# A change to a kernel

A Trainium2 kernel in raw Bass. Each change is traced through the code before it is run; then its result is given, and at the end why.

## The inputs

From the reference program:

~~~python
kernel_name = 'mk_lm_tower_d1_tok_ids768_r4_a3f2ce'
~~~

The reference program's inputs, by name, type and shape:

~~~text
x: int32 [8, 256]
L0_tok_emb: float32 [8000, 192]
L0_tok_Wq: float32 [64, 192]
L0_tok_bq: float32 [192]
L0_tok_Wk: float32 [64, 192]
L0_tok_bk: float32 [192]
L0_tok_Wv: float32 [64, 192]
L0_tok_bv: float32 [192]
L0_tok_Wf: float32 [192, 192]
L0_tok_bf: float32 [192]
L0_tok_g1: float32 [192]
L0_tok_b1: float32 [192]
L0_tok_g2: float32 [192]
L0_tok_b2: float32 [192]
L0_attn_Wq: float32 [192, 192]
L0_attn_Wk: float32 [192, 192]
L0_attn_Wv: float32 [192, 192]
L0_attn_Wo: float32 [192, 192]
L0_attn_proj: float32 [64, 16]
L0_ffn_ln1_g: float32 [192]
L0_ffn_ln1_b: float32 [192]
L0_ffn_qkv_w: float32 [192, 576]
L0_ffn_qkv_b: float32 [576]
L0_ffn_proj_w: float32 [192, 192]
L0_ffn_proj_b: float32 [192]
L0_ffn_ln2_g: float32 [192]
L0_ffn_ln2_b: float32 [192]
L0_ffn_gate_w: float32 [192, 8]
L0_ffn_w1: float32 [8, 192, 768]
L0_ffn_b1: float32 [8, 768]
L0_ffn_w2: float32 [8, 768, 192]
L0_ffn_b2: float32 [8, 192]
~~~

## The kernel

This version passes the check below. Parts that the changes do not touch are left out, as marked.

~~~python
from contextlib import ExitStack
import numpy as np
import concourse.bass as bass
from concourse import mybir
F32 = mybir.dt.float32
BF16 = mybir.dt.bfloat16
I32 = mybir.dt.int32
ALU = mybir.AluOpType
ACT = mybir.ActivationFunctionType
AX = mybir.AxisListType.X
B, S, D, V = 8, 256, 192, 8000
T = B * S
H, HD = 12, 16
G, J = 3, 4
DC = D // 3
C1 = D - 128
M = 64
E, HID = 8, 768
HT = HID // 128
NT = T // 128
QT_ = S // 128
CH = 512
NCH = T // CH
TK = 2
TILES = TK * NT + E - 1
UN = 6
TURNS = (TILES - TILES % UN) // UN
ROW = D + 2
LAYERS = 2
LAYER_LINKS = 90
STEPS = B * G
BN_EPS, LN_EPS, RF_EPS = 1e-5, 1e-5, 1e-4
class Chain:
    def __init__(self, eng, sem):
        self.eng, self.sem, self.base, self.k = eng, sem, 0, 0
    def put(self, ins):
        ins.then_inc(self.sem, 1)
        self.k += 1
    def wait(self):
        self.eng.wait_ge(self.sem, self.base + self.k)
    def link(self, ins):
        self.put(ins)
        self.wait()
    def enter(self, i, per):
        saved = self.base, self.k
        self.base, self.k = i * per + self.base + self.k, 0
        return saved, per
    def leave(self, mark, turns):
        (base, k), per = mark
        assert self.k == per, (self.k, per)
        self.base, self.k = base, k + turns * per
def build(nc, a, out):
    with ExitStack() as ctx:
        def sb(name, shape, dt=F32):
            return ctx.enter_context(nc.sbuf_tensor(name, shape, dt))
        def sem(name):
            return ctx.enter_context(nc.semaphore(name))
        PS = ctx.enter_context(nc.psum_tensor("PS", [128, 8, CH], F32))
# ... lines 59 to 63 left out
        upper = sb("upper", [128, 128])
        ones = sb("ones", [128, 128])
        token_no = sb("token_no", [128, NT], I32)
        marks = sb("marks", [128, NT + TILES])
# ... lines 68 to 104 left out
        w2_s = sb("w2_s", [128, E, HT, D])
# ... lines 106 to 121 left out
        def carve(n, dt=F32):
            flat = w2_s[:].rearrange("p e t d -> p (e t d)")[:, carved[0]:carved[0] + n]
            carved[0] += n
            assert carved[0] <= E * HT * D
            return flat if dt == F32 else flat.bitcast(dt)
        QT = carve(3 * S).rearrange("p (k q) -> p k q", k=3)
        QTb = carve(S, BF16).rearrange("p (k q) -> p k q", k=2)
        KM = carve(3 * J * S).rearrange("p (k j q) -> p k j q", k=3, j=J)
        KMb = carve(J * S, BF16).rearrange("p (k j q) -> p k j q", k=2, j=J)
        VA = carve(2 * QT_ * G * J * 32).rearrange("p (k t g j d) -> p k t g j d", k=2, t=QT_, g=G, j=J)
        rmax = carve(QT_ * J * 16, BF16).rearrange("p (t j d) -> p t j d", t=QT_, j=J)
        FW = QT_ * H * M
        early = w1_1_all[:].rearrange("p e n -> p (e n)")
        P = early[:, 0:8 * QT_ * S].rearrange("p (n j t q) -> p n j t q", n=4, j=2, t=QT_)
        KP, QP = (early[:, n * FW:(n + 1) * FW].rearrange("p (t h m) -> p t h m", t=QT_, h=H) for n in range(2))
        QPT = early[:, 2 * FW:3 * FW].rearrange("p (q t n) -> p q t n", t=QT_, n=128)
        QK = early[:, 3 * FW:4 * FW].rearrange("p (g k q) -> p g k q", g=G, k=2)
# ... lines 139 to 143 left out
        HB = sb("HB", [128, 2 * HT * CH])
# ... lines 145 to 148 left out
        SQ = carve(G * 2 * S).rearrange("p (g k q) -> p g k q", g=G, k=2)
        VB = carve(QT_ * D).rearrange("p (t d) -> p t d", t=QT_)
# ... lines 151 to 154 left out
        CTX = carve(2 * H * HD).rearrange("p (n h d) -> p n h d", h=2, d=HD)
# ... lines 156 to 159 left out
        CT = HB[:, 6 * S:6 * S + 384]
# ... lines 161 to 164 left out
        def area(t, at, *dims):
            n = int(np.prod(dims))
            names = " ".join(f"d{k}" for k in range(len(dims)))
            return t[:, at:at + n].rearrange(f"p ({names}) -> p {names}", **{f"d{k}": v for k, v in enumerate(dims)})
        XR = area(HB, 0, NT, ROW)
        RUN = NT * ROW
# ... lines 171 to 180 left out
        XT = area(xT0, 2 * HID, 2, 2, 128)
        XL = area(HB, RUN + 2 * HID, UN, ROW)
        HD_ = area(nT0, 0, 2, HT, 128)
        YS = area(nT0, 2 * HID, 2, D)
        B1S = sb("B1S", [128, 2, HT])
        slots_d = nc.dram_tensor("slots_d", (TILES * 128, ROW), F32).ap()
        sums_d = nc.dram_tensor("sums_d", (T + 128, D), F32).ap()
        names = """idx_in const_in tok_in weights_in moe_in pad_done out_done
            idx_ready dve_set pool_set pool_turn dve_step emb_sum emb_ps emb_ev h_ready
            in_ready proj_ps v_ps qkv_ev v_ev cast_done smax_ps smax_red mT_ps aug_done st_ps p_ready av_ps av_ev regrouped o_done
            bn_var bn_root bn1_done ffn_ps lnm_ps ln_cent ln_sq lnv_ps ln_root ln_inv ln_all ln_norm ln_aff
            rf_v rf_vev rf_qk rf_qkev rf_diag rf_dgT_ev rf_dgT rf_diagev rf_dd rf_fmax rf_stT rf_std rf_stb rf_stbev
# ... lines 193 to 201 left out
        consts = [(ident, a["c_ident"]), (head_half, a["c_head_half"]),
                  (pos, a["c_pos"].rearrange("(t p) d -> p t d", p=128)), (expert_no, a["c_expert_no"]),
                  (upper, a["c_upper"]), (ones, a["c_ones"]), (token_no, a["c_token_no"]), (marks, a["c_marks"]),
                  (quarter, a["c_quarter"]), (regroup, a["c_regroup"])]
        pads = []
        def by_head(w):
            return w.rearrange("c (g j d) -> c g j d", g=G, j=J)
# ... lines 209 to 219 left out
        def bias_cols(t, v):
            return [(t[32 * j:32 * j + HD, :], v.rearrange("(g j d) -> j d g", g=G, j=J)[j]) for j in range(J)]
# ... lines 222 to 225 left out
        def row(v):
            return v.rearrange("(a d) -> a d", a=1)
        def cols(t, k, v):
            return [(t[:, k, 0:1], v[0:128].rearrange("(p a) -> p a", a=1)),
                    (t[0:C1, k, 1:2], v[128:D].rearrange("(p a) -> p a", a=1))]
# ... lines 231 to 250 left out
        TOK_ZEROED = 3
        DVE_SETS = len(zeroed) + 2
        MEMSETS = 9
        TOK_IN = 16 * (len(tok_plain) + len(tok_heads))
        WEIGHTS_IN = 16 * (len(plain) + len(heads))
        @block.sync
        def _(sp):
# ... lines 258 to 260 left out
            sp.dma_start(tok_kb[:], a["c_kones"]).then_inc(s["pad_done"], 16)
            sp.dma_start(ff_kb[:], a["c_kones"]).then_inc(s["pad_done"], 16)
            for dst, src in tok_plain:
                sp.dma_start(dst, src).then_inc(s["tok_in"], 16)
            sp.wait_ge(s["pad_done"], 32)
            sp.wait_ge(s["dve_set"], TOK_ZEROED)
            for dst, src in tok_heads:
                sp.dma_start(dst, src).then_inc(s["tok_in"], 16)
            for dst, src in plain:
                sp.dma_start(dst, src).then_inc(s["weights_in"], 16)
            sp.wait_ge(s["dve_set"], len(zeroed))
            for dst, src in heads:
                sp.dma_start(dst, src).then_inc(s["weights_in"], 16)
            for dst, src in moe:
                sp.dma_start(dst, src).then_inc(s["moe_in"], 16)
            sp.dma_start(slots_d.rearrange("(n p) c -> p n c", p=128),
                         a["c_empty"][:, None, :].broadcast_to([128, TILES, ROW])).then_inc(s["fill_done"], 16)
            sp.dma_start(sums_d[T:], a["c_empty"][:, 0:D]).then_inc(s["fill_done"], 16)
            sp.wait_ge(s["o_done"], (LAYERS + 1) * STEPS)
            for dst, src in late:
                sp.dma_start(dst, src).then_inc(s["moe_in"], 16)
            sp.wait_ge(s["sum_ev"], NT)
            sp.dma_start(sums_d[0:T].rearrange("(t p) d -> p t d", p=128), rows[:]).then_inc(s["sums_in"], 16)
            sp.wait_ge(s["fill_done"], 32)
            sp.wait_ge(s["scatter_a"], 16 * NT)
            sp.wait_ge(s["scatter_b"], 16 * NT)
            def load(n, c):
                sp.dma_start(XL[:, c, :], slots_d[bass.ds(n * 128, 128), :]).then_inc(tile_in[c], 16)
            for c in range(UN):
                load(c, c)
            with sp.Fori(0, TURNS - 1) as i:
                for c in range(UN):
                    sp.wait_ge(s["y_free"], i * UN + (c + 3))
                    load(i * UN + (c + UN), c)
            for n in range(UN * TURNS, TILES):
                sp.wait_ge(s["y_free"], n - UN + 3)
                load(n, n % UN)
            sp.wait_ge(s["y_added"], 16 * TILES)
            sp.dma_start(out.rearrange("b s d -> (b s) d"), sums_d[0:T]).then_inc(s["out_done"], 16)
            sp.wait_ge(s["out_done"], 16)
        @block.gpsimd
        def _(pool):
            sets = ((mean_w[:], 1.0 / D), (ones12[:], 1.0), (eps_t[:], BN_EPS), (VA, 1.0), (rmax, 0.0), (CTX, 0.0),
                    (KM, 0.0), (bn_g[64:, :, 1:2], 0.0), (bn_b[64:, :, 1:2], 0.0))
            assert len(sets) == MEMSETS
            for k, (t, v) in enumerate(sets):
                if k == MEMSETS - 3:
                    pool.wait_ge(s["idx_ready"], 1)
                    for n in range(NT):
                        pool.indirect_dma_start(rows[:, n, :], None, a["L0_tok_emb"],
                                                bass.IndirectOffsetOnAxis(ap=idx_a[:, n:n + 1], axis=0))\
                            .then_inc(rows_in[n // QT_], 16)
                if k:
                    pool.wait_ge(s["pool_set"], k)
                nc.gpsimd.memset(t, v).then_inc(s["pool_set"], 1)
            pool.wait_ge(s["pool_set"], MEMSETS)
            def then(value, name):
                pool.wait_ge(s[name], value)
                pool.sem_inc(s["pool_turn"], 1)
            def copy_in(src0, src1, b, slot):
                cols = bass.ds(b * S, S)
                nc.gpsimd.tensor_copy(in0[:, slot, :], src0[:, cols]).then_inc(s["in_ready"], 1)
                nc.gpsimd.tensor_copy(in1[:, slot, :], src1[:, cols]).then_inc(s["in_ready"], 1)
            def attention(src0, src1, s0):
                def turn(c, i):
                    then(5 * s0 + 30 * i + (5 * c + 1), "qkv_ev")
                    nc.gpsimd.tensor_copy(QTb[:, c % 2, :], QT[:, c % 3, :]).then_inc(s["cast_done"], 1)
                    then(5 * s0 + 30 * i + (5 * c + 5), "qkv_ev")
                    nc.gpsimd.tensor_copy(KMb[:, c % 2], KM[:, c % 3]).then_inc(s["cast_done"], 1)
                    if c % G == 0 and c // G + 1 < B:
                        copy_in(src0, src1, 2 * i + c // G + 1, (c // G + 1) % 2)
                for c in range(3):
                    turn(c, 0)
                with pool.Fori(0, 3) as i:
                    for c in range(3, 9):
                        turn(c, i)
                for c in range(21, STEPS):
                    turn(c, 0)
            with pool.Fori(0, LAYERS) as l:
                then(l * (2 * NCH) + 2 * NCH, "h_ready")
                attention(hT0, hT1, l * STEPS)
            pool.wait_ge(s["ln_norm"], 2 * NCH)
            pool.sem_inc(s["rf_done"], 1)
            def rf_add(b):
                for k, (x, n) in enumerate(((hT0, 128), (hT1, C1))):
                    dst = x[0:n, bass.ds(b * S, S)]
                    nc.gpsimd.tensor_tensor(dst, dst, yT[0:n, S * k:S * k + S], ALU.add).then_inc(s["rf_done"], 1)
            copy_in(nT0, nT1, 0, 0)
            pool.wait_ge(s["rf_v"], 1)
            copy_in(nT0, nT1, 1, 0)
            with pool.Fori(0, B - 2) as b:
                then(b + 2, "rf_v")
                copy_in(nT0, nT1, b + 2, 0)
                then(b * 2 + 3, "rf_yev")
                rf_add(b)
            for b in (B - 2, B - 1):
                pool.wait_ge(s["rf_yev"], b * 2 + 3)
                rf_add(b)
            pool.wait_ge(s["ln_aff"], 2 * NCH)
            attention(nT0, nT1, LAYERS * STEPS)
            pool.wait_ge(s["fill_done"], 32)
            pool.wait_ge(s["slots_done"], 1)
            for k in range(TK):
                pool.wait_ge(s["meta_done"], k + 1)
                for t in range(NT):
                    if k == 0:
                        pool.wait_ge(s["xr_ev"], t + 1)
                    pool.indirect_dma_start(slots_d, bass.IndirectOffsetOnAxis(ap=slot[:, k, t:t + 1], axis=0),
                                            XR[:, t, :], None).then_inc(s["scatter_b" if k else "scatter_a"], 16)
            pool.wait_ge(s["sums_in"], 16)
            def add_tile(n, c):
                then(n + 3, "y_scaled")
                pool.indirect_dma_start(sums_d, bass.IndirectOffsetOnAxis(ap=XL[:, c, D:D + 1].bitcast(I32), axis=0),
                                        YS[:, c % 2, :], None, compute_op=ALU.add).then_inc(s["y_added"], 16)
                pool.wait_ge(s["y_added"], n * 16 + 16)
                pool.sem_inc(s["y_free"], 1)
            pool.sem_inc(s["y_free"], 2)
            with pool.Fori(0, TURNS) as i:
                for c in range(UN):
                    add_tile(i * UN + c, c)
            for n in range(UN * TURNS, TILES):
                add_tile(n, n % UN)
        @block.tensor
        def _(pe):
            pe.sem_inc(s["y_ps"], 2)
            pe.wait_ge(s["const_in"], 16 * len(consts))
            for b in range(B):
                pe.wait_ge(s["emb_sum"], b + 1)
                if b >= 4:
                    pe.wait_ge(s["emb_ev"], 2 * (b - 3))
                for t in range(QT_):
                    pe.transpose(PS[:, 2 * (b % 4), 128 * t:128 * t + 128], rows[:, QT_ * b + t, 0:128], ident[:])
                    last = pe.transpose(PS[0:C1, 2 * (b % 4) + 1, 128 * t:128 * t + 128], rows[:, QT_ * b + t, 128:D],
                                        ident[:])
                last.then_inc(s["emb_ps"], 1)
            def proj(c, step, wq, wk, batch2):
                g, pb = c % G, (c // G) % 2
                if c % G == 0:
                    pe.wait_ge(s["in_ready"], batch2)
                if c > 0:
                    pe.wait_ge(s["qkv_ev"], 5 * step)
                ins = (in0[:, pb, :], in1[:, pb, :])
                for w, lo in ((wq, 0), (wk, S)):
                    for n, (wt, ch) in enumerate(w):
                        last = pe.matmul(PS[:, 6, lo:lo + S], wt[:, g].rearrange("c j d -> c (j d)"),
                                  ins[ch][0:wt.shape[0]], start=n == 0, stop=n == len(w) - 1)
                last.then_inc(s["proj_ps"], 1)
            def proj_v(c, step, wv):
                pb = (c // G) % 2
                ins = (in0[:, pb, :], in1[:, pb, :])
                if c > 0:
                    pe.wait_ge(s["smax_red"], 4 * step)
                for t in range(QT_):
                    for n, (wt, ch) in enumerate(wv):
                        last = pe.matmul(PS[:, 5, D * t:D * t + D], ins[ch][0:wt.shape[0], 128 * t:128 * t + 128],
                                         wt[:], start=n == 0, stop=n == len(wv) - 1)
                last.then_inc(s["v_ps"], 1)
            def smax(c, step, batch, half):
                p = c % 2
                if half == 0:
                    pe.wait_ge(s["cast_done"], 2 * (step + 1))
                for j in (2 * half, 2 * half + 1):
                    if j == 0 and c > 0:
                        pe.wait_ge(s["aug_done"], step)
                    if j == 1 and c % G == 0:
                        pe.wait_ge(s["v_ev"], batch)
                    if j >= 2:
                        pe.wait_ge(s["smax_red"], 4 * step + j - 1)
                    for t in range(QT_):
                        last = pe.matmul(PS[:, 4 + j % 2, S * t:S * t + S],
                                         QTb[:, p, 128 * t:128 * t + 128], KMb[:, p, j, :], start=True, stop=True)
                    last.then_inc(s["smax_ps"], 1)
            def turn_max(c, step):
                pe.wait_ge(s["smax_red"], 4 * (step + 1))
                for t in range(QT_):
                    last = pe.transpose(PS[:, 4, :].bitcast(BF16)[:, 128 * t:128 * t + 128],
                                        rmax[:, t].rearrange("p j d -> p (j d)"), ident_b[:])
                last.then_inc(s["mT_ps"], 1)
            def scores(c, step, h):
                if c > 0:
                    pe.wait_ge(s["p_ready"], 2 * step + h - 1)
                if h == 0:
                    pe.wait_ge(s["aug_done"], step + 1)
                for t in range(QT_):
                    for j in (2 * h, 2 * h + 1):
                        last = pe.matmul(PS[:, j, S * t:S * t + S], KM[:, c % 3, j, 128 * t:128 * t + 128],
                                         QT[:, c % 3, :], start=True, stop=True)
                last.then_inc(s["st_ps"], 1)
            def weigh(c, step, batch):
                if c > 0:
                    pe.wait_ge(s["o_done"], step)
                pe.wait_ge(s["p_ready"], 2 * (step + 1))
                pe.wait_ge(s["v_ev"], batch)
                for t in range(QT_):
                    for j in range(J):
                        last = pe.matmul(PS[32 * j:32 * j + 32, 7, 0:S], VA[:, (c // G) % 2, t, c % G, j, :],
                                         P[:, 2 * (c % 2) + j // 2, j % 2, t, :], start=t == 0, stop=t == QT_ - 1,
                                         skip_group_check=True)
                last.then_inc(s["av_ps"], 1)
            def group(step):
                pe.wait_ge(s["av_ev"], step + 1)
                pe.matmul(PS[:, 7, S:2 * S], regroup, av, start=True, stop=True).then_inc(s["regrouped"], 1)
            def attention(s0, b0, v0, wq, wk, wv):
                def pj(c, i):
                    proj(c, s0 + 6 * i + c, wq, wk, 2 * (b0 + 2 * i + c // G + 1))
                def turn(c, i):
                    step = s0 + 6 * i + c
                    n1, w1 = (c + 1, step + 1, v0 + 2 * i + ((c + 1) // G + 1)), (c - 1, step - 1, v0 + 2 * i + ((c - 1) // G + 1))
                    scores(c, step, 0)
                    if c + 1 < STEPS:
                        smax(*n1, 0)
                    if c + 2 < STEPS:
                        pj(c + 2, i)
                    scores(c, step, 1)
                    if c + 1 < STEPS:
                        smax(*n1, 1)
                    if c > 0:
                        weigh(*w1)
                    if c + 1 < STEPS:
                        turn_max(c + 1, step + 1)
                    if c > 0:
                        group(step - 1)
                    if c + 2 < STEPS and (c + 2) % G == 0:
                        proj_v(c + 2, step + 2, wv)
                pj(0, 0)
                proj_v(0, s0, wv)
                pj(1, 0)
                smax(0, s0, v0 + 1, 0)
                smax(0, s0, v0 + 1, 1)
                turn_max(0, s0)
                for c in range(3):
                    turn(c, 0)
                with pe.Fori(0, 3) as i:
                    for c in range(3, 9):
                        turn(c, i)
                for c in range(21, STEPS):
                    turn(c, 0)
                weigh(STEPS - 1, s0 + STEPS - 1, v0 + B)
                group(s0 + STEPS - 1)
            def linear(w0, w1, x0, x1, done, ready=None):
                for c in range(NCH):
                    cs = slice(CH * c, CH * c + CH)
                    if ready:
                        pe.wait_ge(s[ready[0]], ready[1] + 2 * (c + 1))
                    for k, (lo, n) in enumerate(((0, 128), (128, C1))):
                        pe.matmul(PS[0:n, 2 * c + k, :], w0[:, lo:lo + n], x0[:, cs], start=True, stop=False)
                        pe.matmul(PS[0:n, 2 * c + k, :], w1[:, lo:lo + n], x1[:, cs], start=False, stop=True)\
                          .then_inc(s[done], 1)
            def layer_norm(x0, x1, n, src_ready=None):
                def spread(c):
                    pe.wait_ge(s["ln_inv"], n * NCH + c + 1)
                    for q in range(4):
                        last = pe.matmul(PS[:, 4 + c, 128 * q:128 * q + 128], quarter[:, q], rstd[:, c, :], start=True, stop=True)
                    last.then_inc(s["ln_all"], 1)
                def means(c):
                    cs = slice(CH * c, CH * c + CH)
                    if src_ready:
                        name, at, per = src_ready
                        pe.wait_ge(s[name], at + per * c)
                    pe.matmul(PS[:, c, :], mean_w[:], x0[:, cs], start=True, stop=False)
                    pe.matmul(PS[:, c, :], mean_w[0:C1, :], x1[0:C1, cs], start=False, stop=True).then_inc(s["lnm_ps"], 1)
                def variances(c):
                    pe.wait_ge(s["ln_sq"], 2 * (n * NCH + c + 1))
                    for k, rows_k in enumerate((128, C1)):
                        for q in range(4):
                            last = pe.matmul(PS[32 * q:32 * q + 32, 4 + c, 0:128], mean_w[0:rows_k, 0:32],
                                             sq[0:rows_k, c % 2, k, 128 * q:128 * q + 128], start=k == 0, stop=k == 1,
                                             skip_group_check=True)
                    last.then_inc(s["lnv_ps"], 1)
                means(0)
                means(1)
                means(2)
                variances(0)
                means(3)
                variances(1)
                spread(0)
                variances(2)
                spread(1)
                variances(3)
                spread(2)
                spread(3)
            pe.wait_ge(s["tok_in"], TOK_IN)
            pe.wait_ge(s["dve_set"], DVE_SETS)
            pe.wait_ge(s["pool_set"], MEMSETS)
            with pe.Fori(0, LAYERS) as l:
                attention(l * STEPS, l * B, l * B, [(tok_wq, 0)], [(tok_wk, 0)], [(tok_wv, 1)])
                linear(tok_wf0, tok_wf1, hT0, hT1, "ffn_ps", ("bn1_done", l * (2 * NCH)))
            pe.wait_ge(s["weights_in"], WEIGHTS_IN)
            layer_norm(hT0, hT1, 0, ("h_ready", LAYERS * 2 * NCH + 2, 2))
            IN0 = 2 * B * LAYERS
            PAIRS = H // 2
            def rf_proj_qk(b, g, bank):
                for k, (wa, wb) in enumerate(((rf_wq0, rf_wq1), (rf_wk0, rf_wk1))):
                    pe.matmul(PS[:, bank, S * k:S * k + S], wa[:, g].rearrange("c j d -> c (j d)"), in0[:, 0, :],
                              start=True, stop=False)
                    last = pe.matmul(PS[:, bank, S * k:S * k + S], wb[:, g].rearrange("c j d -> c (j d)"),
                                     in1[0:C1, 0, :], start=False, stop=True)
                last.then_inc(s["rf_qk"], 1)
            def rf_values():
                for t in range(QT_):
                    ts = slice(128 * t, 128 * t + 128)
                    pe.matmul(PS[:, 7, D * t:D * t + D], in0[:, 0, ts], rf_wv0[:], start=True, stop=False)
                    last = pe.matmul(PS[:, 7, D * t:D * t + D], in1[0:C1, 0, ts], rf_wv1[:], start=False, stop=True)
                last.then_inc(s["rf_v"], 1)
            def rf_squares():
                for g in range(G):
                    last = pe.matmul(PS[32 * g:32 * g + 32, 6, :], head_half[:], SQ[:, g].rearrange("p k q -> p (k q)"),
                                     start=True, stop=True, skip_group_check=True)
                last.then_inc(s["rf_diag"], 1)
            def rf_turn_squares(b):
                pe.wait_ge(s["rf_dgT_ev"], b + 1)
                for n in range(2 * QT_):
                    last = pe.transpose(PS[:, 4, 96 * n:96 * n + 96], diagT[:, 128 * n:128 * n + 128], ident[0:96, 0:96])
                last.then_inc(s["rf_dgT"], 1)
            def rf_features(k):
                for t in range(QT_):
                    for g in range(G):
                        blk = G * t + g
                        last = pe.matmul(PS[:, 3 * (1 - k) + blk // 2, S * (blk % 2):S * (blk % 2) + S],
                                         QK[:, g, k, 128 * t:128 * t + 128], rf_proj[:].rearrange("p j m -> p (j m)"),
                                         start=True, stop=True)
                last.then_inc(s["rf_dd"], 1)
            def rf_turn(b, more):
# ... lines 584 to 601 left out
                for blk in range(2 * PAIRS // 4):
                    for t, k in [(t, k) for t in range(QT_) for k in range(4)]:
                        n, p, r = 4 * blk + k, (4 * blk + k) % PAIRS, 32 * k
                        last = pe.matmul(PS[r:r + 32, 6, 128 * blk:128 * blk + 128],
                                         VB[:, t, 32 * p:32 * p + 32] if n < PAIRS else ones[:, 0:32],
                                         KP[:, t, 2 * p:2 * p + 2, :].rearrange("p h m -> p (h m)"),
                                         start=t == 0, stop=t == QT_ - 1, skip_group_check=True)
# ... lines 609 to 661 left out
            pe.wait_ge(s["ln_aff"], 2 * NCH)
            attention(LAYERS * STEPS, B * LAYERS + B, B * LAYERS, [(ff_wq0, 0), (ff_wq1, 1)], [(ff_wk0, 0), (ff_wk1, 1)],
                      [(ff_wv0, 0), (ff_wv1, 1)])
            pe.wait_ge(s["o_done"], (LAYERS + 1) * STEPS)
            linear(ff_wp0, ff_wp1, oT0, oT1, "xp_ps")
            layer_norm(xT0, xT1, 3, ("x2_done", 2, 2))
# ... lines 668 to 677 left out
            def turn_x(t):
                if t >= 2:
                    pe.wait_ge(s["xr_ev"], t - 1)
                pe.transpose(PS[:, 5 + t % 2, 0:128], nT0[:, 128 * t:128 * t + 128], ident[:])
                pe.transpose(PS[:, 5 + t % 2, 128:D], nT1[0:C1, 128 * t:128 * t + 128], ident[0:C1, 0:C1])\
                  .then_inc(s["xr_ps"], 1)
# ... lines 684 to 687 left out
            pe.matmul(PS[:, 7, 0:NT * E], upper[:], picks, start=True, stop=True)
            pe.matmul(PS[:, 7, NT * E:2 * NT * E], ones[:], picks, start=True, stop=True).then_inc(s["count_ps"], 1)
            for t in range(NT // 2, NT):
                turn_x(t)
# ... lines 692 to 707 left out
            def turn_tile(n, c, i):
                pe.wait_ge(tile_in[c % UN], i * 16 + 16 * (c // UN + 1))
                pe.wait_ge(s["xt_ev"], n * 2 + 2)
                x = XL[:, c % UN, :]
                pe.transpose(PS[:, 4 + c % 2, 0:128], x[:, 0:128], ident[:])
                pe.transpose(PS[0:C1, 4 + c % 2, 128:256], x[:, 128:D], ident[:]).then_inc(s["xt_ps"], 1)
            def up(n, c):
                pe.wait_ge(s["w1_in"], n * 3 + 3)
                pe.wait_ge(s["xt_ev"], n * 2 + 6)
                pe.wait_ge(s["hid_ready"], n * HT + HT)
                for m in range(HT):
                    o = PS[:, 2 * (c % 2) + m // 3, 128 * (m % 3):128 * (m % 3) + 128]
                    w = W1S[c % 2]
                    pe.matmul(o, w[:, 0, 128 * m:128 * m + 128], XT[:, c % 2, 0], start=True, stop=False)
                    last = pe.matmul(o, w[0:C1, 1, 128 * m:128 * m + 128], XT[0:C1, c % 2, 1], start=False, stop=True)
                    if m % 3 == 2:
                        last.then_inc(s["l1_ps"], 1)
            def down(n, c):
                e = pe.value_load(tile_e[0:1, bass.ds(n, 1)], min_val=0, max_val=E - 1)
                pe.wait_ge(s["hid_ready"], n * HT + 3 * HT)
                pe.wait_ge(s["y_scaled"], n + 1)
                for m in range(HT):
                    last = pe.matmul(PS[:, 6 + c % 2, 0:D], HD_[:, c % 2, m], w2_s[:, bass.ds(e, 1), m, :],
                                     start=m == 0, stop=m == HT - 1)
                last.then_inc(s["y_ps"], 1)
            pe.wait_ge(s["tile_e_done"], 1)
            pe.wait_ge(s["sum_ev"], NT)
            turn_tile(0, 0, 0)
            up(0, 0)
            turn_tile(1, 1, 0)
            def step(n, c, i):
                if not (isinstance(n, int) and n + 1 >= TILES):
                    up(n + 1, c + 1)
                if not (isinstance(n, int) and n + 2 >= TILES):
                    turn_tile(n + 2, c + 2, i)
                down(n, c)
            with pe.Fori(0, TURNS) as i:
                for c in range(UN):
                    step(i * UN + c, c, i)
            for n in range(UN * TURNS, TILES):
                step(n, n % UN, TURNS)
        @block.scalar
        def _(act):
            act.sem_inc(s["hid_ready"], 2 * HT)
            act.sem_inc(s["rf_yev"], 1)
            act.sem_inc(s["xt_ev"], 4)
            act.sem_inc(s["y_scaled"], 2)
            act.wait_ge(s["dve_set"], DVE_SETS)
            for b in range(B):
                act.wait_ge(s["emb_ps"], b + 1)
                nc.scalar.copy(hT0[:, S * b:S * b + S], PS[:, 2 * (b % 4), 0:S]).then_inc(s["emb_ev"], 1)
                nc.scalar.copy(hT1[0:C1, S * b:S * b + S], PS[0:C1, 2 * (b % 4) + 1, 0:S]).then_inc(s["emb_ev"], 1)
            def exps(c, step, h, scale):
                act.wait_ge(s["st_ps"], 2 * step + (h + 1))
                nc.scalar.activation(P[:, 2 * (c % 2) + h].rearrange("p j t q -> p (j t q)"),
                                     PS[:, 2 * h:2 * h + 2, :].rearrange("p b q -> p (b q)"), ACT.Exp,
                                     scale=scale).then_inc(s["p_ready"], 1)
            def queries(c, step, func, qb):
                act.wait_ge(s["proj_ps"], step + 1)
                nc.scalar.activation(QT[:, c % 3, :], PS[:, 6, 0:S], func, bias=qb[:, c % G:c % G + 1]).then_inc(s["qkv_ev"], 1)
            def keys(c, func, kb):
                for j in range(J):
                    r = slice(32 * j, 32 * j + 32)
                    nc.scalar.activation(KM[r, c % 3, j, :], PS[r, 6, S:2 * S], func, bias=kb[r, c % G:c % G + 1])\
                      .then_inc(s["qkv_ev"], 1)
            def batch_values(c, batch, func):
                act.wait_ge(s["v_ps"], batch)
                v = VA[:, (c // G) % 2].rearrange("p t g j d -> p (t g j) d")
                nc.scalar.activation(v[:, :, 0:HD], PS[:, 5, 0:QT_ * D].rearrange("p (n d) -> p n d", d=HD), func)\
                  .then_inc(s["v_ev"], 1)
            def values(step):
                act.wait_ge(s["av_ps"], step + 1)
                nc.scalar.copy(av, PS[:, 7, 0:S]).then_inc(s["av_ev"], 1)
            def attention(s0, v0, func, qb, kb, scale):
                def turn(c, i):
                    step = s0 + 6 * i + c
                    exps(c, step, 0, scale)
                    if c + 2 < STEPS:
                        queries(c + 2, step + 2, func, qb)
                        keys(c + 2, func, kb)
                    exps(c, step, 1, scale)
                    if c > 0:
                        values(step - 1)
                    if c + 2 < STEPS and (c + 2) % G == 0:
                        batch_values(c + 2, v0 + 2 * i + ((c + 2) // G + 1), func)
                queries(0, s0, func, qb)
                keys(0, func, kb)
                batch_values(0, v0 + 1, func)
                queries(1, s0 + 1, func, qb)
                keys(1, func, kb)
                for c in range(3):
                    turn(c, 0)
                with act.Fori(0, 3) as i:
                    for c in range(3, 9):
                        turn(c, i)
                for c in range(21, STEPS):
                    turn(c, 0)
                values(s0 + STEPS - 1)
            def layer_norm(y0, y1, n, aff=None):
                for c in range(NCH):
                    cs = slice(CH * c, CH * c + CH)
                    act.wait_ge(s["ln_cent"], 2 * (n * NCH + c + 1))
                    if c >= 2:
                        act.wait_ge(s["lnv_ps"], n * NCH + c - 1)
                    nc.scalar.activation(sq[:, c % 2, 0, :], y0[:, cs], ACT.Square).then_inc(s["ln_sq"], 1)
                    nc.scalar.activation(sq[0:C1, c % 2, 1, :], y1[0:C1, cs], ACT.Square).then_inc(s["ln_sq"], 1)
                for c in range(NCH):
                    act.wait_ge(s["lnv_ps"], n * NCH + c + 1)
                    nc.scalar.activation(rstd[:, c, :], PS[:, 4 + c, 0:128], ACT.Sqrt, bias=eps_t[:, 0:1])\
                      .then_inc(s["ln_root"], 1)
                if aff is not None:
                    for c in range(NCH):
                        cs = slice(CH * c, CH * c + CH)
                        act.wait_ge(s["ln_norm"], 2 * (n * NCH + c + 1))
                        nc.scalar.activation(y0[:, cs], y0[:, cs], ACT.Identity, bias=ln_b[:, aff, 0:1],
                                             scale=ln_g[:, aff, 0:1]).then_inc(s["ln_aff"], 1)
                        nc.scalar.activation(y1[0:C1, cs], y1[0:C1, cs], ACT.Identity, bias=ln_b[0:C1, aff, 1:2],
                                             scale=ln_g[0:C1, aff, 1:2]).then_inc(s["ln_aff"], 1)
            act.wait_ge(s["tok_in"], TOK_IN)
            act.wait_ge(s["pool_set"], MEMSETS)
            with act.Fori(0, LAYERS) as l:
                attention(l * STEPS, l * B, ACT.Relu, tok_qb, tok_kb, float(D) ** -0.5)
                for n in range(2):
                    act.wait_ge(s["bn_var"], l * 4 + 2 * (n + 1))
                    nc.scalar.activation(bn_s[:, 2, :], mv[:, :, 1], ACT.Sqrt, bias=eps_t[:, 0:1])\
                      .then_inc(s["bn_root"], 1)
            act.wait_ge(s["weights_in"], WEIGHTS_IN)
            layer_norm(nT0, nT1, 0)
            def rf_qk(b, g, bank):
                act.wait_ge(s["rf_qk"], b * G + (g + 1))
                for dst, func in ((QK, ACT.Copy), (SQ, ACT.Square)):
                    nc.scalar.activation(dst[:, g].rearrange("p k q -> p (k q)"), PS[:, bank, :], func,
                                         scale=float(HD) ** -0.25).then_inc(s["rf_qkev"], 1)
            def rf_values(b):
                act.wait_ge(s["rf_v"], b + 1)
                nc.scalar.copy(VB, PS[:, 7, 0:QT_ * D].rearrange("p (t d) -> p t d", t=QT_)).then_inc(s["rf_vev"], 1)
            def rf_squares(b):
                act.wait_ge(s["rf_diag"], b + 1)
                nc.scalar.copy(diagT, PS[0:32 * G, 6, :]).then_inc(s["rf_dgT_ev"], 1)
            def rf_exp(b, k, X):
                act.wait_ge(s["rf_sub"], b * 2 + (k + 1))
                v = X.rearrange("p t h m -> p (t h m)")
                nc.scalar.activation(v, v, ACT.Exp).then_inc(s["rf_exp"], 1)
            def rf_turn(b, more):
                if more:
                    rf_qk(b + 1, 0, 7)
                rf_exp(b, 0, KP)
                if more:
                    rf_qk(b + 1, 1, 6)
                    rf_qk(b + 1, 2, 7)
                rf_exp(b, 1, QP)
                act.wait_ge(s["rf_ctT"], b + 1)
                nc.scalar.copy(CT, PS[:, 6, 0:384]).then_inc(s["rf_ctTev"], 1)
                if more:
                    rf_values(b + 1)
# ... lines 863 to 885 left out
            layer_norm(nT0, nT1, 2, 0)
            attention(LAYERS * STEPS, LAYERS * B, ACT.Identity, ff_qb, ff_kb, float(HD) ** -0.5)
            layer_norm(nT0, nT1, 3, 1)
            for c in range(NCH):
                act.wait_ge(s["lg_ps"], c + 1)
                nc.scalar.copy(lgT[:, CH * c:CH * c + CH], PS[0:E, c, :]).then_inc(s["lg_ev"], 1)
            def turned_x(t):
                act.wait_ge(s["xr_ps"], t + 1)
                nc.scalar.copy(XR[:, t, 0:D], PS[:, 5 + t % 2, 0:D]).then_inc(s["xr_ev"], 1)
# ... lines 895 to 907 left out
            def turned(n, c):
                act.wait_ge(s["xt_ps"], n + 1)
                nc.scalar.copy(XT[:, c % 2, 0], PS[:, 4 + c % 2, 0:128]).then_inc(s["xt_ev"], 1)
                nc.scalar.copy(XT[0:C1, c % 2, 1], PS[0:C1, 4 + c % 2, 128:256]).then_inc(s["xt_ev"], 1)
            def hidden(n, c):
                for m in range(HT):
                    if m % 3 == 0:
                        act.wait_ge(s["l1_ps"], n * 2 + (m // 3 + 1))
                    if m == 0:
                        act.wait_ge(s["y_ps"], n + 1)
                    nc.scalar.activation(HD_[:, c % 2, m], PS[:, 2 * (c % 2) + m // 3, 128 * (m % 3):128 * (m % 3) + 128],
                                         ACT.Gelu, bias=B1S[:, c % 2, m:m + 1]).then_inc(s["hid_ready"], 1)
            def scaled(n, c):
                act.wait_ge(s["y_ps"], n + 3)
                act.wait_ge(s["y_free"], n + 1)
                nc.scalar.activation(YS[:, c % 2], PS[:, 6 + c % 2, 0:D], ACT.Copy, scale=XL[:, c % UN, D + 1:D + 2])\
                  .then_inc(s["y_scaled"], 1)
# ... lines 925 to 928 left out
            def step(n, c):
                if not (isinstance(n, int) and n + 1 >= TILES):
                    hidden(n + 1, c + 1)
                if not (isinstance(n, int) and n + 2 >= TILES):
                    turned(n + 2, c + 2)
                scaled(n, c)
# ... lines 935 to 940 left out
        def _(dve):
# ... lines 942 to 945 left out
            dve.wait_ge(s["idx_in"], 16)
            ch.link(ts_(idx_b[:], tok_idx[:], 0, V, ALU.is_lt, ALU.mult))
            ch.link(tt(idx_b[:], idx_b[:], tok_idx[:], ALU.add))
            ts_(idx_a[:], idx_b[:], 0, V - 1, ALU.max, ALU.min).then_inc(s["idx_ready"], 1)
# ... lines 950 to 964 left out
            def maxima(c, step):
                for j in range(J):
                    dve.wait_ge(s["smax_ps"], 4 * step + (j + 1))
                    nc.vector.tensor_reduce(rmax[:, :, j, HD], PS[:, 4 + j % 2, :].rearrange("p (t k) -> p t k", t=QT_),
                                            AX, ALU.max).then_inc(s["smax_red"], 1)
                dve.wait_ge(s["mT_ps"], step + 1)
                tt(QT[:, c % 3, :], QT[:, c % 3, :], PS[:, 4, :].bitcast(BF16)[:, 0:S], ALU.subtract).then_inc(s["aug_done"], 1)
            def normalise(c, step, b, add):
                g = c % G
                lo, cols = 64 * (g % 2), bass.ds(b * S, S)
                rs = slice(lo, lo + 64)
                dve.wait_ge(s["regrouped"], step + 1)
                ch.link(nc.vector.reciprocal(rsum[0:64, :], PS[64:128, 7, S:2 * S]))
                if add:
                    dst = (hT0, hT1)[g // 2][rs, cols]
                    ch.link(tt(on[rs, :], PS[0:64, 7, S:2 * S], rsum[0:64, :], ALU.mult))
                    tt(dst, dst, on[rs, :], ALU.add).then_inc(s["o_done"], 1)
                else:
                    tt((oT0, oT1)[g // 2][rs, cols], PS[0:64, 7, S:2 * S], rsum[0:64, :], ALU.mult).then_inc(s["o_done"], 1)
            def attention(s0, add, src0, src1):
                def turn(c, i):
                    step = s0 + 6 * i + c
                    if c + 1 < STEPS:
                        maxima(c + 1, step + 1)
                    if c > 0:
                        normalise(c - 1, step - 1, 2 * i + (c - 1) // G, add)
                    if add and c > G and c % G == 1:
                        b = 2 * i + (c // G - 1)
                        dve.wait_ge(s["o_done"], step - 1)
                        part_stats(bass.ds(b, 1), bass.ds(b * S, S))
                nc.vector.tensor_copy(in0[:, 0, :], src0[:, 0:S]).then_inc(s["in_ready"], 1)
                nc.vector.tensor_copy(in1[:, 0, :], src1[:, 0:S]).then_inc(s["in_ready"], 1)
                maxima(0, s0)
                for c in range(3):
                    turn(c, 0)
                per = 16 if add else 6
                with dve.Fori(0, 3) as i:
                    mark = ch.enter(i, per)
                    for c in range(3, 9):
                        turn(c, i)
                    ch.leave(mark, 3)
                for c in range(21, STEPS):
                    turn(c, 0)
                normalise(STEPS - 1, s0 + STEPS - 1, B - 1, add)
            def part_stats(k, cs):
                ch.put(nc.vector.bn_stats(stats[:, 0, k, :], hT0[:, cs]))
                ch.put(nc.vector.bn_stats(stats[0:C1, 1, k, :], hT1[0:C1, cs]))
            def batch_norm(n, parts, done, roots):
# ... lines 1013 to 1018 left out
                ch.link(nc.vector.reciprocal(part, part))
                ch.link(tt(scale, part, bn_g[:, n, :], ALU.mult))
                ch.link(tt(part, mv[:, :, 0], scale, ALU.mult))
                ch.link(tt(shift, bn_b[:, n, :], part, ALU.subtract))
                for c in range(NCH):
                    for k, (x, rows_k) in enumerate(((hT0, 128), (hT1, C1))):
                        v = x[0:rows_k, CH * c:CH * c + CH]
                        ts_(v, v, bn_s[0:rows_k, 0, k:k + 1], bn_s[0:rows_k, 1, k:k + 1], ALU.mult, ALU.add)\
                            .then_inc(s[done], 1)
            def layer_norm(x0, x1, y0, y1, n):
# ... lines 1029 to 1033 left out
                def invert(c):
                    dve.wait_ge(s["ln_root"], n * NCH + c + 1)
                    nc.vector.reciprocal(rstd[:, c, :], rstd[:, c, :]).then_inc(s["ln_inv"], 1)
                invert(0)
                for c in range(NCH):
# ... lines 1039 to 1041 left out
                    dve.wait_ge(s["ln_all"], n * NCH + c + 1)
                    tt(y0[:, cs], y0[:, cs], PS[:, 4 + c, :], ALU.mult).then_inc(s["ln_norm"], 1)
                    tt(y1[0:C1, cs], y1[0:C1, cs], PS[0:C1, 4 + c, :], ALU.mult).then_inc(s["ln_norm"], 1)
            dve.wait_ge(s["tok_in"], TOK_IN)
            dve.wait_ge(s["pool_set"], MEMSETS)
            with dve.Fori(0, LAYERS) as l:
                mark = ch.enter(l, LAYER_LINKS)
                dve.wait_ge(s["h_ready"], l * (2 * NCH) + 2)
                attention(l * STEPS, True, hT0, hT1)
                dve.wait_ge(s["o_done"], l * STEPS + STEPS)
                part_stats(B - 1, slice(S * (B - 1), T))
                batch_norm(0, B, "bn1_done", l * 2 + 1)
# ... lines 1054 to 1067 left out
            def wide(v):
                return v[:, :, None].broadcast_to([128, QT_ * H, M])
            def rf_squares(b):
                dve.wait_ge(s["rf_dgT"], b + 1)
                nc.vector.tensor_copy(fsub[:].rearrange("p k t (g j) -> p (k t) g j", j=J),
                                      PS[:, 4, 0:384].rearrange("p (n g r) -> p n g r", g=G, r=32)[:, :, :, 0:J])\
                    .then_inc(s["rf_diagev"], 1)
            def rf_key_maxima(b):
                dve.wait_ge(s["rf_dd"], b * 2 + 1)
                nc.vector.tensor_reduce(flat[1], dd[1], AX, ALU.max).then_inc(s["rf_fmax"], 1)
            def rf_turn(b, more):
                dve.wait_ge(s["rf_stT"], b + 1)
                ch.link(nc.vector.tensor_reduce(stab[:], PS[0:H, 6, 0:S], AX, ALU.max))
                ts_(stab_d[:], ident[0:H, 0:H], stab[:, 0:1], None, ALU.mult).then_inc(s["rf_std"], 1)
                dve.wait_ge(s["rf_stb"], b + 1)
                tt(fsub[:, 1], fsub[:, 1], PS[:, 6, 256:256 + H][:, None, :].broadcast_to([128, QT_, H]), ALU.add)\
                    .then_inc(s["rf_stbev"], 1)
                dve.wait_ge(s["rf_stbev"], b + 1)
                def subtract(k, X):
                    tt(X.rearrange("p t h m -> p (t h) m"), dd[k], wide(sub[k]), ALU.subtract).then_inc(s["rf_sub"], 1)
                def add_eps(n, X):
                    dve.wait_ge(s["rf_exp"], b * 2 + (n + 1))
                    v = X.rearrange("p t h m -> p (t h m)")
                    ts_(v, v, RF_EPS, None, ALU.add).then_inc(s["rf_eps"], 1)
                subtract(1, KP)
                dve.wait_ge(s["rf_dd"], b * 2 + 2)
# ... lines 1094 to 1105 left out
                for o, n, cs in parts:
                    tt(o, PS[0:n, 7, cs], rden[0:n, cs], ALU.mult).then_inc(s["rf_o"], 1)
                if more:
                    rf_key_maxima(b + 1)
# ... lines 1110 to 1120 left out
            dve.wait_ge(s["ln_aff"], 2)
            attention(LAYERS * STEPS, False, nT0, nT1)
            for c in range(NCH):
                cs = slice(CH * c, CH * c + CH)
# ... lines 1125 to 1131 left out
            def by_token(v):
                return v[:, :, None].broadcast_to([128, NT, E])
            numbers = expert_no[:, None, :].broadcast_to([128, NT, E])
            dve.wait_ge(s["lgT_ps"], 1)
            ch.link(nc.vector.tensor_copy(lg.rearrange("p t e -> p (t e)"), PS[:, 4, 0:NT * E]))
            logits = lg
            for n in range(2):
                top, first, pick = gs[:, n, :], gs[:, 3, :], gt[:, 3 + n]
                ch.link(nc.vector.tensor_reduce(top, logits, AX, ALU.max))
                ch.link(tt(gt[:, 0], logits, by_token(top), ALU.is_equal))
                ch.link(stt(gt[:, 1], gt[:, 0], -float(2 * E), numbers, ALU.mult, ALU.add))
                ch.link(nc.vector.tensor_reduce(first, gt[:, 1], AX, ALU.min))
                ch.link(tt(pick, gt[:, 1], by_token(first), ALU.is_equal))
                if n == 0:
                    ch.link(stt(gt[:, 2], pick, -3e38, lg, ALU.mult, ALU.add))
                    logits = gt[:, 2]
            tt(gt[:, 2], gt[:, 3], gt[:, 4], ALU.add).then_inc(s["picks_done"], 1)
# ... lines 1149 to 1152 left out
            dve.wait_ge(s["gate_exp"], 1)
            ch.link(ts_(gs[:, 4, :], gs[:, 2, :], 1.0, None, ALU.add))
            ch.link(nc.vector.reciprocal(gs[:, 4, :], gs[:, 4, :]))
            ch.link(tt(gs[:, 5, :], gs[:, 2, :], gs[:, 4, :], ALU.mult))
            ch.link(tt(gt[:, 0], gt[:, 3], by_token(gs[:, 4, :]), ALU.mult))
            ch.link(tt(gt[:, 1], gt[:, 4], by_token(gs[:, 5, :]), ALU.mult))
            tt(gt[:, 5], gt[:, 0], gt[:, 1], ALU.add).then_inc(s["gates_done"], 1)
            dve.wait_ge(s["gates_done"], 1)
# ... lines 1161 to 1167 left out
            ch.link(tt(count[:], before[:, NT - 1, :], total[:, NT - 1, :], ALU.add))
            ch.link(tt(more, count[:, :, None].broadcast_to([128, E, NT]),
                       marks[:, None, 0:NT].broadcast_to([128, E, NT]), ALU.is_gt))
            ch.link(nc.vector.tensor_reduce(erun[:, 0, 9:9 + E], more, AX, ALU.add))
            for k in range(3):
                x, y = erun[:, k % 2, :], erun[:, (k + 1) % 2, :]
                ch.link(tt(y[:, 8:9 + E], x[:, 8:9 + E], x[:, 8 - 2 ** k:9 + E - 2 ** k], ALU.add))
            first, end = erun[:, 1, 8:8 + E], erun[:, 1, 9:9 + E]
            ch.link(stt(gt[:, 2], first[:, None, :].broadcast_to([128, NT, E]), 128.0, before, ALU.mult, ALU.add))
            ch.link(tt(gt[:, 2], gt[:, 2], inside, ALU.add))
            ch.link(tt(gt[:, 0:2], gt[:, 3:5], gt[:, 2:3].broadcast_to([128, TK, NT, E]), ALU.mult))
            ch.link(nc.vector.tensor_reduce(gs[:, 0:2, :], gt[:, 0:2], AX, ALU.add))
            nc.vector.tensor_copy(slot[:], gs[:, 0:2, :]).then_inc(s["slots_done"], 1)
            dve.wait_ge(s["lgT_ps"], 1)
            ch.link(nc.vector.tensor_copy(XR[:, :, D].bitcast(I32), token_no[:]))
            nc.vector.tensor_copy(XR[:, :, D + 1], gs[:, 4, :]).then_inc(s["meta_done"], 1)
            ch.link(tt(told, end[0:1, None, :].broadcast_to([1, TILES, E]),
                       marks[0:1, NT:, None].broadcast_to([1, TILES, E]), ALU.is_le))
            ch.link(nc.vector.tensor_reduce(tile_f[:], told, AX, ALU.add))
            ts_(tile_e[:], tile_f[:], float(E - 1), None, ALU.min).then_inc(s["tile_e_done"], 1)
            def stage(n, c):
                e = dve.value_load(tile_e[0:1, bass.ds(n, 1)], min_val=0, max_val=E - 1)
                if not isinstance(n, int) or n >= 2:
                    dve.wait_ge(s["l1_ps"], n * 2 - 2)
                w = W1S[c % 2]
                nc.vector.tensor_copy(w[:, 0], w1_0[:, bass.ds(e, 1), :].rearrange("p a n -> p (a n)")).then_inc(s["w1_in"], 1)
                nc.vector.tensor_copy(w[0:C1, 1], w1_1[:, bass.ds(e, 1), :].rearrange("p a n -> p (a n)")).then_inc(s["w1_in"], 1)
                if not isinstance(n, int) or n >= 2:
                    dve.wait_ge(s["hid_ready"], n * HT + HT)
                nc.vector.tensor_copy(B1S[:, c % 2], b1_s[:, bass.ds(e, 1), :].rearrange("p a n -> p (a n)")).then_inc(s["w1_in"], 1)
# ... lines 1198 to 1207 left out
def constants():
# ... lines 1209 to 1229 left out
    c["c_pos"] = pe
    c["c_upper"] = np.triu(np.ones((128, 128), np.float32), 1)
    c["c_ones"] = np.ones((128, 128), np.float32)
    c["c_token_no"] = np.arange(T, dtype=np.int32).reshape(NT, 128).T.copy()
    marks = np.concatenate([128 * np.arange(NT), np.arange(TILES)]).astype(np.float32)
    c["c_marks"] = np.tile(marks, (128, 1))
# ... lines 1236 to 1238 left out
    c["c_expert_no"] = np.tile(np.arange(E, dtype=np.float32), (128, 1))
    return c
def kernel(**inputs):
# ... lines 1242 to 1248 left out
    for name, v in given.items():
# ... lines 1250 to 1252 left out
        aps[name] = nc.dram_tensor(f"in_{name}", v.shape, mybir.dt.from_np(v.dtype), kind="ExternalInput").ap()
    out = nc.dram_tensor("out_0", (B, S, D), F32, kind="ExternalOutput").ap()
# ... lines 1255 to 1258 left out
~~~

## The check

Each version is built for the chip and then run in the instruction-level simulator with its race detector on. The run must end, and the outputs must be finite and agree with the reference within bounds. A version can fail by a data race, a semaphore race, a deadlock, NaN or inf, wrong values, a read of memory that it has not written, or a refusal by the build. The simulator fills memory that was never written with NaN and refuses most reads of bytes that still belong to an earlier tile.

## Change 1, to the kernel above

~~~diff
--- before.py
+++ after.py
@@ -326,7 +326,7 @@
                     then(5 * s0 + 30 * i + (5 * c + 1), "qkv_ev")
                     nc.gpsimd.tensor_copy(QTb[:, c % 2, :], QT[:, c % 3, :]).then_inc(s["cast_done"], 1)
                     then(5 * s0 + 30 * i + (5 * c + 5), "qkv_ev")
-                    nc.gpsimd.tensor_copy(KMb[:, c % 2], KM[:, c % 3]).then_inc(s["cast_done"], 1)
+                    nc.gpsimd.tensor_tensor(KMb[:, c % 2], KM[:, c % 3], ones[:, 0:J, None].broadcast_to([128, J, S]), ALU.mult).then_inc(s["cast_done"], 1)
                     if c % G == 0 and c // G + 1 < B:
                         copy_in(src0, src1, 2 * i + c // G + 1, (c // G + 1) % 2)
                 for c in range(3):
@@ -469,13 +469,13 @@
                     scores(c, step, 0)
                     if c + 1 < STEPS:
                         smax(*n1, 0)
-                    if c + 2 < STEPS:
-                        pj(c + 2, i)
                     scores(c, step, 1)
                     if c + 1 < STEPS:
                         smax(*n1, 1)
                     if c > 0:
                         weigh(*w1)
+                    if c + 3 < STEPS:
+                        pj(c + 3, i)
                     if c + 1 < STEPS:
                         turn_max(c + 1, step + 1)
                     if c > 0:
@@ -485,6 +485,7 @@
                 pj(0, 0)
                 proj_v(0, s0, wv)
                 pj(1, 0)
+                pj(2, 0)
                 smax(0, s0, v0 + 1, 0)
                 smax(0, s0, v0 + 1, 1)
                 turn_max(0, s0)
@@ -782,19 +783,20 @@
                 def turn(c, i):
                     step = s0 + 6 * i + c
                     exps(c, step, 0, scale)
-                    if c + 2 < STEPS:
-                        queries(c + 2, step + 2, func, qb)
-                        keys(c + 2, func, kb)
                     exps(c, step, 1, scale)
                     if c > 0:
                         values(step - 1)
+                    if c + 3 < STEPS:
+                        queries(c + 3, step + 3, func, qb)
+                        keys(c + 3, func, kb)
                     if c + 2 < STEPS and (c + 2) % G == 0:
                         batch_values(c + 2, v0 + 2 * i + ((c + 2) // G + 1), func)
                 queries(0, s0, func, qb)
                 keys(0, func, kb)
                 batch_values(0, v0 + 1, func)
-                queries(1, s0 + 1, func, qb)
-                keys(1, func, kb)
+                for c in (1, 2):
+                    queries(c, s0 + c, func, qb)
+                    keys(c, func, kb)
                 for c in range(3):
                     turn(c, 0)
                 with act.Fori(0, 3) as i:
~~~

### Trace

**Step 1. The diff, in order.**
- Pool `turn`: the cast of `KM[:, c % 3]` to `KMb[:, c % 2]` becomes a `tensor_tensor` multiply with `ones[:, 0:J, None]` broadcast to `[128, J, S]`. The increment of `cast_done` stays.
- PE `turn`: `pj(c + 2, i)` between `smax` half 0 and `scores(c, step, 1)` goes. `pj(c + 3, i)` comes after `weigh`. It touches bank 6, `in0`/`in1`, `in_ready`, `qkv_ev` and `proj_ps`.
- PE prologue: `pj(2, 0)` is added before `smax(0, ...)`.
- ACT `turn`: `queries`/`keys` for c+2 become c+3 and move behind `exps(c, step, 1, scale)` and `values(step - 1)`. They write `QT[:, c % 3]` and `KM[:, c % 3]` and add 5 to `qkv_ev`.
- ACT prologue: `queries(2)` and `keys(2)` are added.

**Step 2. The new Pool operand.**
`KMb[:, c % 2]` is `[128, 4, 256]` bf16, `KM[:, c % 3]` is `[128, 4, 256]` fp32, and `ones` supplies `[128, 4, 1]` repeated over 256. All are in SBUF, which GpSimd may reach. The factor is 1.0, so the values stay.
Who orders the load of `ones` before this read? Pool prints no wait on `const_in` here. However, PE begins with `pe.wait_ge(s["const_in"], 16 * len(consts))`, then increments `proj_ps`; ACT waits on that and increments `qkv_ev`, and Pool waits on `qkv_ev`. The chain orders the load.

**Step 3. Counts and loop indices.**
G is 3 and STEPS is 24. The PE prologue projects 0, 1, 2; turns 0 to 2 project 3, 4, 5; the loop turns 3 to 8 project 6 to 11 on trip 0 and 18 to 23 on trip 2; turn 21 would ask for 24, and `c + 3 < STEPS` stops it. ACT issues the same 24 sets. That gives 24 * 5 = 120 increments of `qkv_ev` per attention, and Pool's base `5 * s0` agrees. Six steps are two batches, so `(c // G) % 2`, `c % 3` and `c % 2` hold in every trip.

**Step 4. Can the new order deadlock?**
PE turn c, `pj(c+3)`, waits for `qkv_ev` at 5*(s0+c+3), which `keys(c+2)` completes in ACT turn c-1. That ACT turn needs `st_ps` of c-1, `av_ps` of c-2 and `proj_ps` of c+2, all issued in PE turn c-1 or before.
ACT turn c needs `values(c-1)`, fed by `weigh(c-1)`, which PE issues just before `pj(c+3)`.
For c = 0, `pj(3)` waits for `in_ready` of batch 1. Pool does `copy_in` in its turn 0 after casts fed by `qkv_ev` 1 and 5. No cycle appears. In the prologue, `pj(2)` waits for `qkv_ev` at 10, which `keys(1)` reaches after `proj_ps` 2. This closes too.

**Step 5. Are `in0`/`in1` overwritten early?**
Pool turn 3k writes batch k+1 into slot (k+1)%2, last read by projection 3k-1. Pool has already waited for `qkv_ev` of step 3k, which follows `proj_ps` of 3k, issued later on PE. The Trainium skill's "TensorE: Matmul & The Clock Gate" states that matmuls complete in program order, so the earlier reader is finished. `proj_v` of batch k-1 is issued earlier still.

**Step 6. Are `QT` and `KM` slots overwritten early?**
ACT turn c writes slot c%3 for step c+3. Its readers at step c are `scores(c, ·)`, the Pool casts and the DVE subtraction. `exps(c, step, 1, scale)` comes first and waits for `st_ps` at 2*step+2, after both score groups. Scores wait for `aug_done`, behind `mT_ps`, `smax_red`, `smax_ps` and `cast_done`. All readers are behind the overwrite. Slots 0, 1, 2 in the prologue are distinct.

**Step 7. Bank 6.**
Each projection with c > 0 waits for `qkv_ev` at 5*step, so ACT has read the previous projection out. `pj(2)` is covered by 10, `pj(3)` by 15.

**Step 8. `QTb` and `KMb`, two slots: steady state.**
Pool writes slot c%2 for step c while step c-2 was its last user. Pool itself waits only on `qkv_ev`, through `then(5 * s0 + 30 * i + (5 * c + 1), "qkv_ev")`. Does that wait still imply that `smax(c-2)` is over?
For c = 3: `queries(3)` waits for `proj_ps` of 3, from `pj(3)` in PE turn 0. In that turn `smax(1, ·, 0)` and `smax(1, ·, 1)` come before `pj(3)`. PE order covers slot 1. For c = 9 in trip 0, `pj(9)` is in turn 6, behind `smax(7)`. For c = 23, `pj(23)` is in turn 20, behind `smax(21)`. The steady state closes.

**Step 9. `QTb` and `KMb`: the prologue, c = 2.**
Slot 2%2 = 0 belongs to step 0 until `smax(0)` has read it. PE issues `pj(0)`, `proj_v(0)`, `pj(1)`, `pj(2)`, then `smax(0, s0, v0 + 1, 0)` and half 1. So `proj_ps` of 2 says nothing about `smax(0)`. ACT's prologue runs `queries(2)` at once after `keys(1)`, before any `exps`, and raises `qkv_ev` to 11 and then 15 with s0 = 0.
Pool turn 0 casts into slot 0 and copies batch 1; turn 1 waits for 6 and 10 and casts into slot 1; turn 2 waits for 11 and writes `QTb[:, 0, :]`, then waits for 15 and writes `KMb[:, 0]`.
PE's `smax(0)` reads `QTb[:, 0, ...]` and `KMb[:, 0, j, :]` for j = 0 to 3 after `cast_done` at 2. Its halves also wait for `v_ev` (j = 1) and `smax_red` at 1 and 2 (j = 2, 3), so its reads stretch over DVE reductions.

**Step 10. Does another path order these?**
Before the change, `queries(2)` stood behind `exps(0, ·, 0)`, whose `st_ps` followed `aug_done` of step 0 and therefore all of `smax(0)`. The move removes that path.
Pool has no wait on `smax_ps`, `smax_red` or `aug_done`; `copy_in` waits on nothing; `pool_turn` is raised by Pool itself. `cast_done` at 2 orders only the step 0 casts before the PE reads, not the step 2 writes after them. Nothing separates the write at c = 2 from the reads of `smax(0)`. The same holds at each attention start, s0 = 24 and 48 included.

**Step 11. Weighing.**
The counts, banks, `in0`, `QT`/`KM` and the new multiply all close, and no wait cycle was found. The unordered pair in step 9 lies in the first attention's prologue, and a race detector should report it whichever access lands first. Wrong values from stale or new keys are possible, but only on some schedules, and they rank below it. The forecast is a data race on slot 0 of `QTb`/`KMb`, between Pool's cast for step 2 and PE's `smax(0)`.

Verdict before the run: it fails with a data race (chance of passing: 4 in 100).

### Result

The version failed with a data race.

~~~text
RaceCondition: Single-core race (core 0)
WRITE(w2_s) without proper synchronization with prior op READ(w2_s) which is PE instruction #43, but this WRITE is only synchronized with PE instructions through #40.
Prior Instruction I-1009 :  PE Matmult wait:S[v_ev]>=R[PE_tmp_978] out=[dt.float32@PS_set+2560:[[4096, 128], [1, 256]]] in=[dt.bfloat16@w2_s_set+8448:[[18432, 128], [1, 256]], dt.bfloat16@w2_s_set+1536:[[18432, 128], [1, 128]]] start_tensor_calc=True stop_tensor_calc=True tile_size=(128, 128) tile_position=(0, 0) 
[cut]
~~~

## Trying a fix

Step 9 found it. `w2_s` offsets 8448 and 1536 are `KMb` slot 0, j = 1, and `QTb` slot 0; PS+2560 is bank 5: `smax(0)`, PE #43. The WRITE knows PE only through #40. Its own line is cut, likely Pool's step 2 cast.

~~~diff
--- before.py
+++ after.py
@@ -486,7 +486,7 @@
                 proj_v(0, s0, wv)
                 pj(1, 0)
-                pj(2, 0)
                 smax(0, s0, v0 + 1, 0)
                 smax(0, s0, v0 + 1, 1)
+                pj(2, 0)
                 turn_max(0, s0)
                 for c in range(3):
~~~

With `pj(2, 0)` behind both halves of `smax(0)`, `proj_ps` of step 2 follows those reads; `queries(2)` and Pool's casts inherit that order. Counts stay. A new deadlock is the risk, but `smax(0)` needs only the step 0 casts, `v_ev` and `smax_red`, none behind `pj(2)`, and `pj(3)` still follows it. Later steps have `smax(c-2)` before `pj(c)`. A hidden second fault in the moved projections is the remaining doubt. Chance of passing: 90 in 100.

The patched version passed the check.

The run confirms that `pj(2, 0)` behind both halves of `smax(0)` closes the race and brings no deadlock; the patched version was not run on a chip. The patch cures the fault: a matmul raises `proj_ps` for step 2 only after the reads. It gives up issuing the step 2 projection ahead of `smax(0)`; the loop still projects three steps ahead. All three attentions share the mended lines.

## Why change 1 failed

Rule, from message and code: a write must be ordered after every earlier read of its bytes, and an increment vouches only for work ordered before it. In the passing kernel `queries(2)` followed `exps(0, ...)`, hence `aug_done` and all of `smax(0)`. A chip is exposed too: the Trainium skill's big-picture page says engines run in parallel and synchronize only through semaphores. No run shows corruption there.

The trace in hindsight. The forecast was right, and steps 9 and 10 decided it. Recounted: 24 * 5 = 120 increments of `qkv_ev` per attention; it reaches 10 after `keys(1)` and 11 and 15 for step 2. The steady state of step 8 holds: `pj(3)` follows `smax(1)`, `pj(23)` follows `smax(21)`. The pass of the patched version agrees: the check found nothing else unordered, such as `in0` or `KM` reuse, and no deadlock. The deciding steps rest on printed lines. The offsets read in the try also rest on where `carved` starts, which is in left-out lines; with a start of 0 they come out as the message prints them. The writer's line is cut, but the counts name it: 32 transposes and the eight matmuls of `pj(0, 0)`, `proj_v(0, s0, wv)`, `pj(1, 0)` and `pj(2, 0)` make #40, and #43 is the first matmul of `smax(0)` at j = 1. In the printed attention code only Pool's casts write the bytes that it reads.

Step 6 words one order the wrong way round: the overwrite is behind all readers, not the readers behind the overwrite. Its conclusion stands.

To carry over. When a producer is moved earlier, check each reused buffer fed from it in the prologue separately: the wait that covered slot reuse may hold in the loop only because of issue order that the prologue lacks.
